# A change to a kernel

A Trainium2 kernel in Tile. Each change is traced through the code before it is run; then its result is given, and at the end why.

## The inputs

The reference program's inputs, by name, type and shape:

~~~text
L0_attn_a_hidden_states: float32 [2, 512, 512]
L0_attn_a_q_codes: int32 [512, 4096]
L0_attn_a_q_scales: float32 [4, 4096]
L0_attn_a_k_codes: int32 [512, 1024]
L0_attn_a_k_scales: float32 [4, 1024]
L0_attn_a_v_codes: int32 [512, 1024]
L0_attn_a_v_scales: float32 [4, 1024]
L0_attn_a_o_codes: int32 [4096, 512]
L0_attn_a_o_scales: float32 [32, 512]
L0_attn_b_Wq: float32 [512, 512]
L0_attn_b_Wk: float32 [512, 128]
L0_attn_b_Wv: float32 [512, 128]
L0_attn_b_Wo: float32 [512, 512]
L0_ffn_gate_w: float32 [8, 512]
L0_ffn_lora_A: float32 [8, 64, 512]
L0_ffn_lora_B: float32 [8, 512, 64]
~~~

## The kernel

This version passes the check below.

~~~python
from contextlib import ExitStack
import numpy as np
import concourse.bass as bass
import concourse.tile as tile
from concourse import mybir
from concourse.bass import ts
from concourse.masks import make_causal_mask, make_identity
from concourse._compat import with_exitstack
F32 = mybir.dt.float32
I32 = mybir.dt.int32
F32R = mybir.dt.float32r
AF = mybir.ActivationFunctionType
ALU = mybir.AluOpType
AX = mybir.AxisListType
PSUM = bass.MemoryType.PSUM
P = 128
B, S, DM = 2, 512, 512
NT = S // P
NC = DM // P
A_NH, A_NKV, A_HD = 32, 8, 128
A_G = A_NH // A_NKV
U = 512
B_NH, B_NKV, B_HD = 32, 8, 16
B_G = B_NH // B_NKV
STRIP = 32
NE, RANK = 8, 64
EPS = 1e-5
MASK = -1e30
@with_exitstack
def kernel_body(
    ctx: ExitStack,
    tc: tile.TileContext,
    x_in: bass.AP,
    q_codes: bass.AP,
    q_scales: bass.AP,
    k_codes: bass.AP,
    k_scales: bass.AP,
    v_codes: bass.AP,
    v_scales: bass.AP,
    o_codes: bass.AP,
    o_scales: bass.AP,
    wq_b: bass.AP,
    wkv_b: bass.AP,
    wo_b: bass.AP,
    gate_w: bass.AP,
    lora_a: bass.AP,
    lora_b: bass.AP,
    rope_a: bass.AP,
    rope_b: bass.AP,
    out: bass.AP,
):
    nc = tc.nc
    const = ctx.enter_context(tc.tile_pool(name="const", bufs=1))
    big = ctx.enter_context(tc.tile_pool(name="big", bufs=2))
    small = ctx.enter_context(tc.tile_pool(name="small", bufs=4))
    x = {}
    def load_x(which, b, pool, tag):
        xb = pool.tile([P, NT, DM], F32, tag=tag, name=f"x_{which}_{b}")
        for t in range(NT):
            nc.sync.dma_start(xb[:, t, :], x_in[b, ts(t, P), :])
            x[b, t] = xb[:, t, :]
    ident = const.tile([P, P], F32, tag="ident", name="ident")
    make_identity(nc, ident)
    mask = const.tile([P, P], F32, tag="mask", name="mask")
    make_causal_mask(nc, mask, MASK)
    tri = const.tile([P, S], F32, tag="tri", name="tri")
    nc.gpsimd.memset(tri[:, : S - P], 0.0)
    nc.gpsimd.tensor_copy(tri[:, S - P :], mask)
    eps = const.tile([P, 1], F32, tag="eps", name="eps")
    nc.gpsimd.memset(eps, EPS)
    root = const.tile([P, 1], F32, tag="root", name="root")
    nc.scalar.activation(root, eps, AF.Sqrt)
    order = const.tile([P, NE], F32, tag="order", name="order")
    for e in range(NE):
        nc.gpsimd.memset(order[:, e : e + 1], float(NE - e))
    def norm_transposed(b, which, pool, tag, take=None):
        var = small.tile([P, NT, 2], F32, tag="mv", name=f"mv_{which}_{b}")
        for t in range(NT):
            st = small.tile([P, 6], F32, tag="st", name=f"st_{which}_{b}_{t}")
            nc.vector.bn_stats(st, x[b, t])
            nc.vector.bn_aggr(var[:, t, :], st)
        std = small.tile([P, NT], F32, tag="std", name=f"std_{which}_{b}")
        nc.scalar.activation(std, var[:, :, 1], AF.Sqrt, bias=eps)
        rstd = small.tile([P, NT], F32, tag="rstd", name=f"rstd_{which}_{b}")
        nc.vector.reciprocal(rstd, std)
        xT = None if take else xtp.tile([P, NC, S], F32, tag="xnT", name=f"xnT_{which}_{b}")
        for t in range(NT):
            xn = x[b, t] if take else lnp.tile([P, DM], F32, tag="xn", name=f"xn_{which}_{b}_{t}")
            nc.vector.tensor_scalar(
                xn, x[b, t], var[:, t, 0:1], rstd[:, t : t + 1], ALU.subtract, ALU.mult
            )
            pt = pool.tile([P, NC, P], F32, tag=tag, name=f"pxT_{which}_{b}_{t}")
            for c in range(NC):
                nc.tensor.transpose(pt[:, c, :], xn[:, ts(c, P)], ident)
            if take:
                take(t, pt)
            else:
                nc.scalar.copy(xT[:, :, ts(t, P)], pt)
        return xT
    homes, banks, lora = {}, [], {}
    def place(kind, shape, name):
        if kind == "bank":
            pool, tag = banks[0]
            banks.append(banks.pop(0))
        else:
            pool, tag = homes[kind]
        return pool.tile(shape, F32, tag=tag, name=name)
    gw = const.tile([P, NC, STRIP], F32, tag="gw", name="gw")
    nc.gpsimd.memset(gw, 0.0)
    fold = const.tile([P, NE], F32, tag="fold", name="fold")
    nc.vector.tensor_reduce(
        fold, ident.rearrange("p (c e) -> p e c", e=STRIP)[:, :NE, :], AX.X, ALU.add
    )
    gate = ctx.enter_context(tc.tile_pool(name="gate", bufs=1))
    def load_lora(pool, tags):
        for k, src in (("a", lora_a), ("b", lora_b)):
            if k in tags:
                lora[k] = pool.tile([P, NC, DM], F32, tag=tags[k], name=f"lora_{k}")
                nc.sync.dma_start(lora[k], src.rearrange("(c p) n -> p c n", p=P))
    def halves(src, hi, lo):
        nc.scalar.copy(hi, src)
        nc.vector.tensor_tensor(lo, src, hi.bitcast(F32), ALU.subtract)
    MM = 0.9
    def norm_parts(b, which):
        var = small.tile([P, NT, 2], F32, tag="mv", name=f"mv_{which}_{b}")
        for t in range(NT):
            st = small.tile([P, 6], F32, tag="st", name=f"st_{which}_{b}_{t}")
            nc.vector.bn_stats(st, x[b, t])
            nc.vector.bn_aggr(var[:, t, :], st)
        std = small.tile([P, NT], F32, tag="std", name=f"std_{which}_{b}")
        nc.scalar.activation(std, var[:, :, 1], AF.Sqrt, bias=eps)
        rstd = small.tile([P, NT], F32, tag="rstd", name=f"rstd_{which}_{b}")
        nc.vector.reciprocal(rstd, std)
        yield 7.0
        xT = place("xT", [P, NC, S], f"xnT_{which}_{b}")
        for t in range(NT):
            xn = place("xn", [P, DM], f"xn_{which}_{b}_{t}")
            nc.vector.tensor_scalar(
                xn, x[b, t], var[:, t, 0:1], rstd[:, t : t + 1], ALU.subtract, ALU.mult
            )
            pt = place("bank", [P, NC, P], f"pxT_{which}_{b}_{t}")
            for c in range(NC):
                nc.tensor.transpose(pt[:, c, :], xn[:, ts(c, P)], ident)
            nc.scalar.copy(xT[:, :, ts(t, P)], pt)
            yield MM
        return xT
    def experts(b, which, store):
        xT = yield from norm_parts(b, which)
        nm = f"{which}_{b}"
        def st(tag, n=1):
            return gate.tile([P, NT, n], F32, tag=tag, name=f"{tag}_{nm}")
        def each(a):
            return a.to_broadcast([P, NT, NE])
        pg = place("bank", [P, S], f"pg_{nm}")
        for c in range(NC):
            nc.tensor.matmul(pg[ts(c, STRIP)], gw[:, c, :], xT[:, c, :], start=True, stop=True)
        shares = place("xn", [P, S], f"shares_{nm}")
        nc.scalar.copy(shares, pg)
        yield MM
        hT = place("hT", [P, NC, S], f"hT_{nm}")
        def ranks(er):
            ph = place("bank", [P, S], f"ph_{nm}_{er}")
            for c in range(NC):
                nc.tensor.matmul(
                    ph, lora["a"][:, c, ts(er, P)], xT[:, c, :], start=(c == 0), stop=(c == NC - 1)
                )
                if c == NC - 1:
                    nc.scalar.copy(hT[:, er, :], ph)
                yield MM
        yield from ranks(0)
        lg = place("bank", [P, NT, NE], f"lg_{nm}")
        for t in range(NT):
            nc.tensor.matmul(lg[:, t, :], shares[:, ts(t, P)], fold, start=True, stop=True)
        mx, pr, den, rden = st("gmx"), st("gp", NE), st("gden"), st("grden")
        nc.vector.tensor_reduce(mx, lg, AX.X, ALU.max)
        nc.vector.tensor_tensor(pr, lg, each(mx), ALU.subtract)
        nc.scalar.activation(pr, pr, AF.Exp)
        nc.vector.tensor_reduce(den, pr, AX.X, ALU.add)
        nc.vector.reciprocal(rden, den)
        nc.vector.tensor_tensor(pr, pr, each(rden), ALU.mult)
        yield MM
        best, hot = [], []
        left = pr
        for n in range(2):
            m, key, km, oh = st(f"m{n}"), st(f"key{n}", NE), st(f"km{n}"), st(f"oh{n}", NE)
            nc.vector.tensor_reduce(m, left, AX.X, ALU.max)
            nc.vector.tensor_tensor(key, left, each(m), ALU.is_equal)
            nc.vector.tensor_tensor(
                key, key, order.unsqueeze(1).to_broadcast([P, NT, NE]), ALU.mult
            )
            nc.vector.tensor_reduce(km, key, AX.X, ALU.max)
            nc.vector.tensor_tensor(oh, key, each(km), ALU.is_equal)
            best.append(m)
            hot.append(oh)
            if n == 0:
                left = st("left", NE)
                nc.vector.scalar_tensor_tensor(left, oh, -2.0, pr, ALU.mult, ALU.add)
        tot, rtot, w = st("tot"), st("rtot"), st("gw", NE)
        nc.vector.tensor_tensor(tot, best[0], best[1], ALU.add)
        nc.vector.reciprocal(rtot, tot)
        nc.vector.tensor_tensor(w, hot[0], hot[1], ALU.add)
        nc.vector.tensor_tensor(w, w, pr, ALU.mult)
        nc.vector.tensor_tensor(w, w, each(rtot), ALU.mult)
        for er in range(1, NC):
            yield from ranks(er)
        for t in range(NT):
            we = place("we", [P, NE, RANK], f"we_{nm}_{t}")
            nc.gpsimd.tensor_copy(we, w[:, t, :].unsqueeze(2).to_broadcast([P, NE, RANK]))
            wef = we.rearrange("p e r -> p (e r)")
            tp = place("bank", [P, NC, P], f"wT_{nm}_{t}")
            for er in range(NC):
                nc.tensor.transpose(tp[:, er, :], wef[:, ts(er, P)], ident)
            part = hT[:, :, ts(t, P)]
            nc.vector.tensor_tensor(part, part, tp, ALU.mult)
            yield MM
        for t in range(NT):
            py = place("bank", [P, DM], f"py_{nm}_{t}")
            for c in range(NC):
                nc.tensor.matmul(
                    py, hT[:, c, ts(t, P)], lora["b"][:, c, :], start=(c == 0), stop=(c == NC - 1)
                )
                if c == NC - 1:
                    nc.vector.tensor_tensor(x[b, t], x[b, t], py, ALU.add)
                    if store:
                        nc.sync.dma_start(out[b, ts(t, P), :], x[b, t])
                yield MM
    with ExitStack() as actx:
        xp = actx.enter_context(tc.tile_pool(name="xa", bufs=1))
        kvp = actx.enter_context(tc.tile_pool(name="kv", bufs=4))
        tabs = actx.enter_context(tc.tile_pool(name="tabs", bufs=1))
        rp = actx.enter_context(tc.tile_pool(name="rope", bufs=2))
        qtp = actx.enter_context(tc.tile_pool(name="qT", bufs=4))
        pp = actx.enter_context(tc.tile_pool(name="p", bufs=2))
        ptp = actx.enter_context(tc.tile_pool(name="pT", bufs=2))
        atp = actx.enter_context(tc.tile_pool(name="attnT", bufs=2))
        accp = actx.enter_context(tc.tile_pool(name="acc", bufs=1))
        wkvp = actx.enter_context(tc.tile_pool(name="wkv", bufs=2))
        wpool = actx.enter_context(tc.tile_pool(name="w", bufs=4))
        ps_tp = actx.enter_context(tc.tile_pool(name="ps_tp", bufs=2, space=PSUM))
        ps_o = actx.enter_context(tc.tile_pool(name="ps_o", bufs=2, space=PSUM))
        ps_mm = actx.enter_context(tc.tile_pool(name="ps_mm", bufs=2, space=PSUM))
        ps_sc = actx.enter_context(tc.tile_pool(name="ps_sc", bufs=2, space=PSUM))
        def own_scales(scales, rows, what):
            sc = rp.tile([P, P], F32, tag="own", name=f"rows_{what}")
            nc.sync.dma_start(sc[:rows], scales.rearrange("u (r d) -> (u r) d", d=P))
            tp = ps_o.tile([P, P], F32, tag="o", name=f"ps_s_{what}")
            nc.tensor.transpose(tp[:, :rows], sc[:rows], ident[:rows, :rows])
            own = tabs.tile([P, P], F32, tag=f"s{what}", name=f"s_{what}")
            nc.vector.tensor_copy(own[:, :rows], tp[:, :rows])
            return own
        def whole(codes, u, what, pool=wpool, gpsimd=False):
            cd = big.tile([P, NC * U], I32, tag="big", name=f"codes_{what}_{u}")
            nc.sync.dma_start(cd, codes[u])
            w = pool.tile([P, NC, U], F32R, tag="w", name=f"w_{what}_{u}")
            wf = w.rearrange("p c n -> p (c n)")
            if gpsimd:
                nc.gpsimd.tensor_scalar(wf, cd, -8.0, 1.0, ALU.add, ALU.mult)
            else:
                nc.scalar.activation(wf, cd, AF.Copy, bias=-8.0)
            return w
        wkv, xh, xl, own = {}, {}, {}, {}
        load_x("a", 0, ptp, "pT")
        own["k"] = own_scales(k_scales, 2 * 4 * NC, "k")
        wkv["k"] = whole(k_codes, 0, "k", wkvp, gpsimd=True)
        own["q"] = own_scales(q_scales, 8 * 4 * NC, "q")
        wq = {0: whole(q_codes, 0, "q")}
        load_x("a", 1, ptp, "pT")
        def two_parts(b):
            xh[b] = xp.tile([P, NC, S], F32R, tag=f"xh{b}", name=f"xh_{b}")
            xl[b] = xp.tile([P, NC, S], F32R, tag=f"xl{b}", name=f"xl_{b}")
            norm_transposed(
                b, "a", ps_tp, "tp",
                lambda t, pt: halves(pt, xh[b][:, :, ts(t, P)], xl[b][:, :, ts(t, P)]),
            )
        two_parts(0)
        tab = tabs.tile([P, 2, S], F32, tag="tab", name="tab")
        nc.sync.dma_start(tab, rope_a)
        own["v"] = own_scales(v_scales, 2 * 4 * NC, "v")
        wkv["v"] = whole(v_codes, 0, "v", wkvp, gpsimd=True)
        two_parts(1)
        so = own_scales(o_scales, A_NH * NC, "o")
        acc = {b: accp.tile([P, NC, S], F32, tag=f"acc{b}", name=f"acc_{b}") for b in range(B)}
        def projected(kind, w, u, h, b, nm):
            r = rp.tile([P, S], F32, tag=f"r{kind}", name=f"r_{nm}")
            for c in range(NC):
                ps = ps_mm.tile([P, S], F32, tag="mm", name=f"ps_{nm}_{c}")
                nc.tensor.matmul(ps, w[:, c, ts(h, A_HD)], xh[b][:, c, :], start=True, stop=False)
                nc.tensor.matmul(ps, w[:, c, ts(h, A_HD)], xl[b][:, c, :], start=False, stop=True)
                n = (u * NC + c) * 4 + h
                s = own[kind][:, n : n + 1]
                if c == 0:
                    nc.scalar.activation(r, ps, AF.Copy, scale=s)
                else:
                    nc.vector.scalar_tensor_tensor(r, ps, s, r, ALU.mult, ALU.add)
                yield
            return r
        def rotated(dst, kind, w, u, h, b, nm):
            r = yield from projected(kind, w, u, h, b, nm)
            rs = rp.tile([P, S], F32, tag=f"rs{kind}", name=f"rs_{nm}")
            nc.vector.tensor_tensor(rs[0:64], r[64:128], tab[64:128, 1, :], ALU.mult)
            nc.vector.tensor_tensor(rs[64:128], r[0:64], tab[0:64, 1, :], ALU.mult)
            nc.gpsimd.tensor_tensor(r, r, tab[:, 0, :], ALU.mult)
            nc.gpsimd.tensor_tensor(dst, r, rs, ALU.add)
            yield
        def values_of(dst, w, u, h, b, nm):
            r = yield from projected("v", w, u, h, b, nm)
            tp = ps_tp.tile([P, NT, P], F32, tag="tp", name=f"tp_{nm}")
            for t in range(NT):
                nc.tensor.transpose(tp[:, t, :], r[:, ts(t, P)], ident)
            nc.scalar.copy(dst, tp)
            yield
        def softmaxed(prs, qT, kT, nm):
            for i in range(NT):
                n = (i + 1) * P
                if i % 2 == 0:
                    den = small.tile([P, 2], F32, tag="den", name=f"den_{nm}_{i}")
                sc = ps_sc.tile([P, S], F32, tag="sc", name=f"sc_{nm}_{i}")
                nc.tensor.matmul(sc[:, :n], qT[:, ts(i, P)], kT[:, :n], start=True, stop=True)
                nmx = small.tile([P, 1], F32, tag="nmx", name=f"nmx_{nm}_{i}")
                nc.vector.tensor_tensor_reduce(
                    sc[:, :n], sc[:, :n], tri[:, S - n :], -(A_HD**-0.5), 3e38,
                    ALU.add, ALU.min, nmx,
                )
                pr = pp.tile([P, n], F32, tag=f"p{i}", name=f"p_{nm}_{i}")
                nc.scalar.activation(
                    pr, sc[:, :n], AF.Exp, bias=nmx, scale=-1.0,
                    accum_out=den[:, i % 2 : i % 2 + 1],
                )
                prs.append(pr)
                if i % 2:
                    rden = small.tile([P, 2], F32, tag="rden", name=f"rden_{nm}_{i}")
                    nc.vector.reciprocal(rden, den)
                    for j in (i - 1, i):
                        nc.gpsimd.tensor_scalar(
                            prs[j], prs[j], rden[:, j % 2 : j % 2 + 1], 1.0, ALU.mult, ALU.mult
                        )
                yield
        def weighted(ah, al, prs, v, nm):
            pT = ptp.tile([P, NT, S], F32, tag="pT", name=f"pT_{nm}")
            for i in range(NT):
                tp = ps_tp.tile([P, NT, P], F32, tag="tp", name=f"tp_{nm}_{i}")
                for j in range(i + 1):
                    nc.tensor.transpose(tp[:, j, :], prs[i][:, ts(j, P)], ident)
                nc.scalar.copy(pT[:, 0 : i + 1, ts(i, P)], tp[:, 0 : i + 1, :])
                yield
            av = ps_tp.tile([P, S], F32, tag="tp", name=f"av_{nm}")
            for j in range(NT):
                nc.tensor.matmul(
                    av[:, j * P :], v[:, j, :], pT[:, j, j * P :], start=(j == 0), stop=(j == NT - 1)
                )
            halves(av, ah, al)
            yield
        def output(w, h, head, b, ah, al, nm):
            for n in range(NC):
                ps = ps_o.tile([P, S], F32, tag="o", name=f"ps_o_{nm}_{n}")
                nc.tensor.matmul(ps, w[:, h, ts(n, P)], ah, start=True, stop=False)
                nc.tensor.matmul(ps, w[:, h, ts(n, P)], al, start=False, stop=True)
                s, to = so[:, head * NC + n : head * NC + n + 1], acc[b][:, n, :]
                if head == 0:
                    nc.scalar.activation(to, ps, AF.Copy, scale=s)
                elif n == 0:
                    part = rp.tile([P, S], F32, tag="part", name=f"part_{nm}")
                    nc.scalar.activation(part, ps, AF.Copy, scale=s)
                    nc.gpsimd.tensor_tensor(to, to, part, ALU.add)
                else:
                    nc.vector.scalar_tensor_tensor(to, ps, s, to, ALU.mult, ALU.add)
                yield
        def in_turn(*stages):
            stages = list(stages)
            while stages:
                stages = [st for st in stages if next(st, stages) is not stages]
        def added(b):
            for t in range(NT):
                tp = place("bank", [P, NC, P], f"px_{b}_{t}")
                for n in range(NC):
                    nc.tensor.transpose(tp[:, n, :], acc[b][:, n, ts(t, P)], ident)
                nc.vector.tensor_tensor(
                    x[b, t], x[b, t], tp.rearrange("p n f -> p (n f)"), ALU.add
                )
                yield
        def paired(stage):
            for _ in range(4):
                next(stage, None)
                next(stage, None)
                yield
        kTs, vs = {}, {}
        def keys_values(g):
            u, h = divmod(g, 4)
            if g == 4:
                wkv["k"] = whole(k_codes, u, "k", wkvp)
                wkv["v"] = whole(v_codes, u, "v", wkvp)
            for b in range(B):
                kTs[g, b] = kvp.tile([P, S], F32, tag="kT", name=f"kT_{g}_{b}")
                vs[g, b] = kvp.tile([P, NT, P], F32, tag="v", name=f"v_{g}_{b}")
                yield from rotated(kTs[g, b], "k", wkv["k"], u, h, b, f"k_{g}_{b}")
                yield from values_of(vs[g, b], wkv["v"], u, h, b, f"v_{g}_{b}")
        def chain(*stages):
            for stage in stages:
                yield from stage
        def some(stage, n):
            for _ in range(n):
                next(stage, None)
                yield
        more = keys_values(0)
        in_turn(some(more, 5))
        units = [(g, b, h) for g in range(A_NKV) for b in range(B) for h in range(A_G)]
        wo, qTs, prs, ats = {}, {}, {}, {}
        for n in range(len(units) + 4):
            turn = []
            def at(lag):
                if 0 <= n - lag < len(units):
                    g, b, h = units[n - lag]
                    return (g, b, h, f"{g}_{b}_{h}")
            if at(3):
                g, b, h, nm = at(3)
                ats[g, b, h] = [
                    atp.tile([P, S], F32R, tag=f"a{k}", name=f"a{k}_{nm}") for k in "hl"
                ]
                turn.append(weighted(*ats[g, b, h], prs.pop((g, b, h)), vs[g, b], nm))
            if at(0):
                g, b, h, nm = at(0)
                if (b, h) == (0, 0):
                    if g:
                        wq[g] = whole(q_codes, g, "q")
                    wo[g] = whole(o_codes, g, "o")
                    after = keys_values(g + 1) if g + 1 < A_NKV else iter(())
                    more = chain(more, after)
                qTs[g, b, h] = qtp.tile([P, S], F32, tag="qT", name=f"qT_{nm}")
                turn.append(rotated(qTs[g, b, h], "q", wq[g], g, h, b, f"q_{nm}"))
            if at(4):
                g, b, h, nm = at(4)
                turn.append(output(wo[g], h, g * A_G + h, b, *ats.pop((g, b, h)), nm))
            if at(2):
                g, b, h, nm = at(2)
                prs[g, b, h] = []
                turn.append(softmaxed(prs[g, b, h], qTs.pop((g, b, h)), kTs[g, b], nm))
            turn.append(some(more, 3 + (units[min(n, 63)][0] == 0)))
            if n == 60:
                nc.sync.dma_start(gw[:, :, :NE], gate_w)
                load_lora(wkvp, {"a": "w", "b": "w"})
                for b in range(B):
                    load_x("r", b, big, "big")
                homes.update(xT=(wpool, "w"), hT=(wpool, "w"), xn=(rp, "rq"), we=(rp, "rsq"))
                banks[:] = [(ps_mm, "mm"), (ps_sc, "sc")]
                early = chain(added(0), experts(0, "f1", False))
            if n >= 64:
                turn.append(paired(early))
            in_turn(*turn)
        in_turn(added(1), early)
    xtp = ctx.enter_context(tc.tile_pool(name="xnT", bufs=2))
    w2 = ctx.enter_context(tc.tile_pool(name="w2", bufs=1))
    load_lora(w2, {"a": "la"})
    wq2 = w2.tile([P, NC, DM], F32, tag="wq2", name="wq2")
    nc.sync.dma_start(wq2, wq_b.rearrange("(c p) n -> p c n", p=P))
    wkv2 = w2.tile([P, NC, 256], F32, tag="wkv2", name="wkv2")
    nc.sync.dma_start(wkv2, wkv_b.rearrange("(c p) n -> p c n", p=P))
    tabb = w2.tile([P, NT, 4, B_HD], F32, tag="tabb", name="tabb")
    nc.sync.dma_start(tabb, rope_b)
    load_lora(w2, {"b": "lb"})
    wo2 = w2.tile([P, NC, DM], F32, tag="wo2", name="wo2")
    for sp in range(4):
        for par in range(2):
            at = sp * STRIP + par * B_HD
            for kh in range(2):
                nc.sync.dma_start(
                    wo2[at : at + B_HD, 2 * kh : 2 * kh + 2, :],
                    wo_b.rearrange("(k s g r d) n -> k s r d g n", k=2, s=4, g=2, r=2)[kh, sp, par],
                )
    HALF = P // 2
    NQ = 5
    qs = [w2.tile([P, 2, S], F32, tag=f"qs{n}", name=f"qs_{n}") for n in range(NQ)]
    ks = [w2.tile([P, 4, S], F32, tag=f"ks{n}", name=f"ks_{n}") for n in range(2)]
    HM = HALF + 2
    mmp = [w2.tile([P, NT, HM], F32R, tag=f"mm{n}", name=f"mm_{n}") for n in range(2)]
    vpads = [
        w2.tile([P, NT, 2, 4, STRIP], F32, tag=f"vpad{n}", name=f"vpad_{n}") for n in range(B)
    ]
    for pad in (*ks, *qs, *vpads, *(mm.bitcast(F32) for mm in mmp)):
        nc.gpsimd.memset(pad, 0.0)
    for pad in ks:
        for sp in range(4):
            at = (1 - sp % 2) * HALF
            nc.gpsimd.memset(pad[at : at + 2, sp, :], -1.0)
    for pad in vpads:
        for t in range(NT):
            for kh in range(2):
                nc.gpsimd.memset(pad[:, t, kh, :, B_HD : B_HD + 1], 1.0)
    temps = ctx.enter_context(tc.tile_pool(name="temps", bufs=4))
    wep = ctx.enter_context(tc.tile_pool(name="we", bufs=2))
    bp = ctx.enter_context(tc.tile_pool(name="b", bufs=1))
    hp = ctx.enter_context(tc.tile_pool(name="hT", bufs=1))
    hlp = ctx.enter_context(tc.tile_pool(name="hl", bufs=1))
    dram = ctx.enter_context(tc.tile_pool(name="dram", bufs=2, space=bass.MemoryType.DRAM))
    ptp = ctx.enter_context(tc.tile_pool(name="pT2", bufs=6))
    ps_x = ctx.enter_context(tc.tile_pool(name="ps_x", bufs=5, space=PSUM))
    ps_n = ctx.enter_context(tc.tile_pool(name="ps_n", bufs=1, space=PSUM))
    ps_f = ctx.enter_context(tc.tile_pool(name="ps_f", bufs=2, space=PSUM))
    homes.update(xT=(xtp, "xnT"), xn=(temps, "t"), hT=(hp, "hT"), we=(wep, "we"))
    ALONE, BESIDE = [(ps_x, "x")], [(ps_f, "f")]
    banks[:] = ALONE
    def rope_heads(ps, nh, t, first, nm):
        hd = B_HD // 2
        src = ps.rearrange("p (h d) -> p h d", d=B_HD)
        rc = temps.tile([P, B_NH, B_HD], F32, tag="t", name=f"rc_{nm}")
        rs = temps.tile([P, B_NH, B_HD], F32, tag="t", name=f"rs_{nm}")
        cos, sin = tabb[:, t, first : first + 1, :], tabb[:, t, first + 1 : first + 2, :]
        nc.vector.tensor_tensor(rc[:, :nh], src, cos.to_broadcast([P, nh, B_HD]), ALU.mult)
        for to, of in ((0, hd), (hd, 0)):
            nc.vector.tensor_tensor(
                rs[:, :nh, to : to + hd],
                src[:, :, of : of + hd],
                sin[:, :, to : to + hd].to_broadcast([P, nh, hd]),
                ALU.mult,
            )
        turned = temps.tile([P, B_NH * B_HD], F32, tag="rot", name=f"rot_{nm}", bufs=2)
        nc.gpsimd.tensor_tensor(
            turned[:, : nh * B_HD].rearrange("p (b d h) -> p b h d", d=B_HD, h=B_NKV),
            rc[:, :nh].rearrange("p (b h) d -> p b h d", h=B_NKV),
            rs[:, :nh].rearrange("p (b h) d -> p b h d", h=B_NKV),
            ALU.add,
        )
        return turned
    qTs, khls = {}, {}
    def projections(b):
        xT = yield from norm_parts(b, "b")
        v = vpads[b]
        khl = khls[b] = bp.tile([P, 2, S], F32R, tag="khl", name=f"khl_{b}")
        def keys_turned(t, rk):
            tp = place("bank", [P, P], f"tpk_{b}_{t}")
            nc.tensor.transpose(tp, rk[:, :P], ident)
            halves(tp, khl[:, 0, ts(t, P)], khl[:, 1, ts(t, P)])
        old = None
        for t in range(NT):
            nm = f"b_{b}_{t}"
            pkv = place("bank", [P, DM], f"pkv_{nm}")
            for c in range(NC):
                nc.tensor.matmul(
                    pkv[:, :256], xT[:, c, ts(t, P)], wkv2[:, c, :], start=(c == 0), stop=(c == NC - 1)
                )
                if c == 1:
                    yield MM
            rk = rope_heads(pkv[:, 0:128], B_NKV, t, 0, f"k{nm}")
            for kh in range(2):
                nc.scalar.copy(
                    v[:, t, kh, :, :B_HD],
                    pkv[:, 128 + kh * 64 : 192 + kh * 64].rearrange("p (s d) -> p s d", d=B_HD),
                )
            if old:
                keys_turned(*old)
            old = t, rk
            yield MM
        qT = qTs[b] = bp.tile([P, NC, S], F32, tag=f"qT{b}", name=f"qT_{b}")
        def queries_turned(t, rq):
            tp = place("bank", [P, NC, P], f"tpq_{b}_{t}")
            for c in range(NC):
                nc.tensor.transpose(tp[:, c, :], rq[:, ts(c, P)], ident)
            nc.scalar.copy(qT[:, :, ts(t, P)], tp)
        for t in range(NT):
            nm = f"b_{b}_{t}"
            pq = place("bank", [P, DM], f"pq_{nm}")
            for c in range(NC):
                nc.tensor.matmul(
                    pq, xT[:, c, ts(t, P)], wq2[:, c, :], start=(c == 0), stop=(c == NC - 1)
                )
                if c == 0 and t == 0:
                    keys_turned(*old)
                if c == NC - 1:
                    rq = rope_heads(pq, B_NH, t, 2, f"q{nm}")
                yield MM
            if t:
                queries_turned(*old)
                yield 0.5
            old = t, rq
        yield 3 * MM
        queries_turned(*old)
    pairs = [
        (b, kh, g, pr) for b in range(B) for kh in range(2) for g in range(B_G) for pr in range(2)
    ]
    STEPS, LEAD, HELD = 3, 8, 1
    mms, nums, oNs, pTs = {}, {}, {}, {}
    dens = {}
    def spread(hl, nm, order):
        to = dram.tile([4, P, S], F32, tag=f"spread{nm[0]}", name=f"spread_{nm}")
        for twice in range(2):
            nc.sync.dma_start(
                to[order[twice]].rearrange("n r s -> r n s"), hl.bitcast(F32)
            )
        return to.rearrange("n (d h) s -> (n d) h s", h=B_NKV)
    kparts, qparts = {}, {}
    def keys_in(b, kh):
        if kh == 0:
            kparts[b] = spread(khls[b], f"k_{b}", (slice(0, 4, 2), slice(1, 4, 2)))
        for h in range(2):
            nc.sync.dma_start(
                ks[kh][ts(h, HALF), h : 4 : 2, :], kparts[b][:, kh * 4 + h : kh * 4 + 4 : 2, :]
            )
    def queries_halved(p):
        b, kh, g, _ = pairs[p]
        hl = hlp.tile([P, 2, S], F32R, tag="hl", name=f"hl_{p}")
        src = qTs[b][:, kh * 2 + g // 2, :]
        nc.scalar.copy(hl[:, 0, :], src)
        nc.gpsimd.tensor_tensor(hl[:, 1, :], src, hl[:, 0, :].bitcast(F32), ALU.subtract)
        to = spread(hl, f"q_{p}", (slice(0, 2), slice(2, 4)))
        for n in range(4):
            qparts[p + n] = to
    def queries_in(p):
        _, _, g, pr = pairs[p]
        of = qparts.pop(p)
        for h in range(2):
            nc.sync.dma_start(qs[p % NQ][ts(h, HALF), h, :], of[:, (g % 2) * 4 + pr * 2 + h, :])
    def maxima():
        for p, (b, kh, g, pr) in enumerate(pairs):
            q, k = qs[p % NQ].bitcast(F32R), ks[kh].bitcast(F32R)
            top = small.tile([P, NT, 2], F32, tag="top", name=f"top_{p}")
            for tiles in ((0, 1), (3,), (2,)):
                sc = [
                    ps_x.tile([P, S], F32, tag="x", name=f"sc_b_{p}_{tiles[0]}_{h}")
                    for h in range(2)
                ]
                parts, at = [], 0
                for i in tiles:
                    n = (i + 1) * P
                    parts += [(i, n, h, sc[h][:, at : at + n]) for h in range(2)]
                    at += n
                for i, n, h, part in parts:
                    rows = ts(h, HALF)
                    nc.tensor.matmul(
                        part, q[rows, h, ts(i, P)], k[rows, pr * 2 + h, :n], start=True, stop=True
                    )
                for i, n, h, part in parts:
                    nc.vector.tensor_tensor_reduce(
                        part, part, tri[:, S - n :], 1.0, -3e38, ALU.add, ALU.max,
                        top[:, i, h : h + 1],
                    )
                if tiles == (2,):
                    mm = mms[p] = mmp[p % len(mmp)]
                    for h in range(2):
                        at = (1 - h) * HALF
                        nc.gpsimd.tensor_copy(mm[:, :, at], top[:, :, h])
                        nc.gpsimd.tensor_tensor(
                            mm[:, :, at + 1], top[:, :, h], mm[:, :, at].bitcast(F32), ALU.subtract
                        )
                yield
    def maxima_in(p):
        mm = mms.pop(p).bitcast(F32)
        tp = ps_x.tile([P, S], F32, tag="x", name=f"tpm_{p}")
        for t in range(NT):
            nc.tensor.transpose(tp[:HM, ts(t, P)], mm[:, t, :], ident)
        for h in range(2):
            rows = slice((1 - h) * HALF, (1 - h) * HALF + 2)
            nc.scalar.copy(qs[p % NQ][rows, h, :].bitcast(F32R), tp[rows, :])
    due = []
    def probabilities():
        for p, (b, kh, g, pr) in enumerate(pairs):
            q, k = qs[p % NQ].bitcast(F32R), ks[kh].bitcast(F32R)
            for tiles in ((0,), (1,), (3, 2)):
                wide = sum(S - j * P for j in tiles)
                for h in range(2):
                    sp = pr * 2 + h
                    st = ps_x.tile([P, S], F32, tag="x", name=f"st_b_{p}_{tiles[0]}_{h}")
                    pT = ptp.tile(
                        [P, wide], F32, tag=f"pT{wide}", name=f"pT_b_{p}_{tiles[0]}_{h}",
                        bufs=5 if wide == S else 8,
                    )
                    at = 0
                    for j in tiles:
                        n = S - j * P
                        nc.tensor.matmul(
                            st[:, at : at + n], k[:, sp, ts(j, P)], q[:, h, j * P :],
                            start=True, stop=True,
                        )
                        pTs[b, kh, g, j, sp] = pT[:, at : at + n]
                        at += n
                    nc.scalar.activation(pT, st[:, :wide], AF.Exp)
                    diag = pT[:, : len(tiles) * P].rearrange("p (m n) -> p m n", n=P)
                    nc.gpsimd.affine_select(
                        diag, diag, [[0, len(tiles)], [1, P]], ALU.is_ge, 0.0,
                        base=0, channel_multiplier=-1,
                    )
                if pr == 1:
                    for j in sorted(tiles):
                        pT4 = [pTs.pop((b, kh, g, j, n)) for n in range(4)]
                        due.append(lambda a=(b, kh, g, j, pT4): weighted_b(*a))
                yield
    def weighted_b(b, kh, g, j, pT):
        first, last = j == 0, j == NT - 1
        if first:
            nums[b, kh, g] = ps_n.tile([P, S], F32, tag="num", name=f"num_b_{b}_{kh}_{g}")
        for sp in range(4):
            nc.tensor.matmul(
                nums[b, kh, g][ts(sp, STRIP), j * P :], vpads[b][:, j, kh, sp, :], pT[sp],
                start=first, stop=last,
            )
        if not last:
            return
        c, par = kh * 2 + g // 2, g % 2
        if par == 0:
            got = oNs[b, c] = bp.tile([P, S], F32, tag="oN", name=f"oN_b_{b}_{c}", bufs=6)
        else:
            got = temps.tile([P, S], F32, tag="t", name=f"o1_b_{b}_{c}")
        nc.scalar.copy(got, nums.pop((b, kh, g)))
        row, pair = (c % 2) * 2 + par, (b, kh)
        if row == 0:
            dens[pair] = bp.tile([P, S], F32, tag=f"dens{kh}", name=f"dens_b_{b}_{kh}")
            nc.gpsimd.memset(dens[pair], 1.0)
        nc.sync.dma_start(dens[pair][row:P:STRIP, :], got[B_HD:P:STRIP, :])
        if par == 1:
            for sp in range(4):
                at = sp * STRIP
                nc.sync.dma_start(oNs[b, c][at + B_HD : at + STRIP, :], got[at : at + B_HD, :])
        if row == 3:
            quotients.append(divided(b, kh))
    quotients, ready = [], set()
    def divided(b, kh):
        for _ in range(2):
            yield MM
        rden = temps.tile([P, S], F32, tag="t", name=f"rden_b_{b}_{kh}")
        for n in range(2):
            part = ts(n, S // 2)
            nc.vector.reciprocal(rden[:, part], dens[b, kh][:, part])
            yield MM
        for n in range(2):
            c = kh * 2 + n
            rb = temps.tile([P, S], F32, tag="t", name=f"rb_b_{b}_{c}")
            nc.vector.stream_shuffle(rb, rden, [n * 2 + par for par in range(2) for _ in range(B_HD)])
            yield MM
            nc.vector.tensor_tensor(oNs[b, c], oNs[b, c], rb, ALU.mult)
            ready.add((b, c))
    def output_b(b, cs):
        while not all((b, c) in ready for c in cs):
            yield MM
        for i in range(NT):
            po = place("bank", [P, DM], f"po_{b}_{i}_{cs[0]}")
            for c in cs:
                nc.tensor.matmul(
                    po, oNs[b, c][:, ts(i, P)], wo2[:, c, :], start=(c == cs[0]), stop=(c == cs[-1])
                )
                if c == cs[-1]:
                    nc.vector.tensor_tensor(x[b, i], x[b, i], po, ALU.add)
                yield MM
    def run(*stages):
        stages = list(stages)
        while stages:
            stages = [st for st in stages if next(st, stages) is not stages]
    def chain(*stages):
        for st in stages:
            yield from st
    def parts(stage, n):
        for _ in range(n):
            next(stage, None)
    later, now = experts(1, "f1", False), projections(0)
    parts(later, 6)
    while next(now, None) is not None:
        parts(now, 1)
        parts(later, 1)
    for kh in range(2):
        keys_in(0, kh)
    queries_halved(0)
    for p in range(2):
        queries_in(p)
    parts(later, 14)
    ms, ps = maxima(), probabilities()
    total = len(pairs) * STEPS
    half = total // 2
    banks[:] = BESIDE
    side = chain(later, projections(1))
    pace, left, col = 1.05, 0.0, 0.0
    for step in range(total + LEAD):
        with tc.manual_schedule(engines={mybir.EngineType.PE}):
            if step == half - 8:
                run(side)
                keys_in(1, 0)
            if step == half - 4:
                side = output_b(0, (0, 1))
                pace, left = 0.38, 0.0
            if step == half + LEAD:
                keys_in(1, 1)
            if step == half + LEAD + 10:
                side = chain(side, output_b(0, (2, 3)), experts(0, "f2", True))
                pace, left = 1.05, 0.0
            if step == total - 6:
                side = chain(output_b(1, (0, 1)), side)
                pace, left = 1.5, 0.0
            quotients[:] = [q for q in quotients if next(q, None) is not None]
            p, at = divmod(step + 4, STEPS)
            if at == 0 and p % 4 == 3 and p + 1 < len(pairs):
                queries_halved(p + 1)
            if at == 0 and 2 <= p < len(pairs):
                queries_in(p)
            p, at = divmod(step - 4, STEPS)
            if at == 0 and 0 <= p < len(pairs):
                maxima_in(p)
            if LEAD <= step:
                next(ps)
            if step < total:
                next(ms)
            col += 2 / 3
            while col >= 1:
                col -= 1
                if len(due) > HELD:
                    due.pop(0)()
            left += pace
            while left > 0:
                got = next(side, None)
                if got is None:
                    left = 0.0
                else:
                    left -= got
    banks[:] = ALONE
    while due:
        due.pop(0)()
    run(*quotients)
    parts(side, 6)
    run(output_b(1, (2, 3)))
    run(side, experts(1, "f2", True))
def _rope_a():
    f4 = np.float32
    inv = (f4(1.0) / f4(10000.0) ** (np.arange(0, A_HD, 2, dtype=f4) / f4(A_HD))).astype(f4)
    f = np.arange(S, dtype=f4)[:, None] * inv[None, :]
    cos, sin = np.cos(f.astype(np.float64)).T, np.sin(f.astype(np.float64)).T
    c, s = np.concatenate([cos, cos]), np.concatenate([sin, -sin])
    return np.ascontiguousarray(np.stack([c, s], axis=1).astype(f4))
def _rope_b():
    f4 = np.float32
    theta, factor, hi, lo, length = f4(500000.0), f4(32.0), f4(4.0), f4(1.0), f4(1024.0)
    idx = np.arange(0, B_HD, 2, dtype=f4) / f4(B_HD)
    freq = (f4(1.0 / (2.0 * np.pi)) * theta ** (-idx)).astype(f4)
    low, high = f4(1.0 / 1024.0), f4(4.0 / 1024.0)
    scaled = np.where(freq < low, freq / factor, freq)
    smooth = np.clip((length * freq - lo) / (hi - lo), f4(0.0), f4(1.0))
    mid = (f4(1.0) - smooth) * (freq / factor) + smooth * freq
    freq = np.where((freq >= low) & (freq <= high), mid, scaled).astype(f4)
    phase = (f4(2.0 * np.pi) * np.arange(S, dtype=f4))[:, None] * freq[None, :]
    cos, sin = np.cos(phase.astype(np.float64)), np.sin(phase.astype(np.float64))
    c, s = np.concatenate([cos, cos], axis=1), np.concatenate([-sin, sin], axis=1)
    scale = B_HD**-0.5
    tab = np.stack([c, s, c * scale, s * scale], axis=1).astype(f4)
    return np.ascontiguousarray(tab.reshape(NT, P, 4, B_HD).transpose(1, 0, 2, 3))
def _codes_in(codes, split):
    a = codes.reshape(NC, P, -1, U)
    if split:
        a = a.reshape(NC, P, -1, 4, A_HD // 2, 2).swapaxes(4, 5)
    return a.reshape(NC, P, -1, U).transpose(2, 1, 0, 3).reshape(-1, P, NC * U)
def _scales_in(scales, split):
    a = scales
    if split:
        a = a.reshape(NC, -1, 4, A_HD // 2, 2).swapaxes(3, 4)
    return a.reshape(NC, -1, U).transpose(1, 0, 2).reshape(-1, NC * U)
def kernel(**inputs):
    import concourse.bacc as _bacc
    from concourse.bass_utils import run_bass_kernel_spmd as _run
    a = {name: np.asarray(v) for name, v in inputs.items()}
    pa, pb, pf = "L0_attn_a_", "L0_attn_b_", "L0_ffn_"
    laid = {"x": a[pa + "hidden_states"]}
    for w in "qkv":
        laid[w + "_codes"] = _codes_in(a[f"{pa}{w}_codes"], w != "v")
        laid[w + "_scales"] = _scales_in(a[f"{pa}{w}_scales"], w != "v")
    laid["o_codes"] = (
        a[pa + "o_codes"].reshape(A_NKV, A_G, P, DM).transpose(0, 2, 1, 3).reshape(A_NKV, P, A_G * DM)
    )
    laid["o_scales"] = a[pa + "o_scales"].reshape(A_NKV, A_G * DM)
    laid["wq_b"] = (
        a[pb + "Wq"].reshape(DM, 2, 4, B_G, B_HD).transpose(0, 1, 3, 2, 4).reshape(DM, DM)
    )
    laid["wkv_b"] = np.concatenate([a[pb + "Wk"], a[pb + "Wv"]], axis=1)
    laid["wo_b"] = a[pb + "Wo"]
    laid["gate_w"] = a[pf + "gate_w"].reshape(NE, NC, P).transpose(2, 1, 0)
    laid["lora_a"] = a[pf + "lora_A"].reshape(NE * RANK, DM).T
    laid["lora_b"] = a[pf + "lora_B"].transpose(0, 2, 1).reshape(NE * RANK, DM)
    laid["rope_a"] = _rope_a()
    laid["rope_b"] = _rope_b()
    nc = _bacc.Bacc("TRN2", target_bir_lowering=False, num_devices=1)
    arrays, args = {}, []
    for name, v in laid.items():
        v = np.ascontiguousarray(v)
        arrays[f"in_{name}_dram"] = v
        args.append(
            nc.dram_tensor(
                f"in_{name}_dram", v.shape, mybir.dt.from_np(v.dtype), kind="ExternalInput"
            ).ap()
        )
    args.append(nc.dram_tensor("out_0_dram", (B, S, DM), F32, kind="ExternalOutput").ap())
    with tile.TileContext(nc) as tc:
        kernel_body(tc, *args)
    r = _run(nc, [arrays], core_ids=[0])
    return r.results[0]["out_0_dram"]
~~~

## The check

Each version is built for the chip and then run in the instruction-level simulator with its race detector on. The run must end, and the outputs must be finite and agree with the reference within bounds. A version can fail by a data race, a semaphore race, a deadlock, NaN or inf, wrong values, a read of memory that it has not written, or a refusal by the build. The simulator fills memory that was never written with NaN and refuses most reads of bytes that still belong to an earlier tile. Tile gives a tile its slot at its first write; tiles of one tag take their slots in the order in which the code first writes them, while other ready work may be reordered; a deadlock over slots is found when the kernel is built.

## Change 1, to the kernel above

~~~diff
--- before.py
+++ after.py
@@ -466,11 +466,10 @@
                     wo2[at : at + B_HD, 2 * kh : 2 * kh + 2, :],
                     wo_b.rearrange("(k s g r d) n -> k s r d g n", k=2, s=4, g=2, r=2)[kh, sp, par],
                 )
-    HALF = P // 2
+    HALF, HM = P // 2, P // 2 + 2
     NQ = 5
     qs = [w2.tile([P, 2, S], F32, tag=f"qs{n}", name=f"qs_{n}") for n in range(NQ)]
     ks = [w2.tile([P, 4, S], F32, tag=f"ks{n}", name=f"ks_{n}") for n in range(2)]
-    HM = HALF + 2
     mmp = [w2.tile([P, NT, HM], F32R, tag=f"mm{n}", name=f"mm_{n}") for n in range(2)]
     vpads = [
         w2.tile([P, NT, 2, 4, STRIP], F32, tag=f"vpad{n}", name=f"vpad_{n}") for n in range(B)
@@ -576,7 +575,7 @@
     pairs = [
         (b, kh, g, pr) for b in range(B) for kh in range(2) for g in range(B_G) for pr in range(2)
     ]
-    STEPS, LEAD, HELD = 3, 8, 1
+    LEAD = 2
     mms, nums, oNs, pTs = {}, {}, {}, {}
     dens = {}
     def spread(hl, nm, order):
@@ -612,35 +611,34 @@
         for p, (b, kh, g, pr) in enumerate(pairs):
             q, k = qs[p % NQ].bitcast(F32R), ks[kh].bitcast(F32R)
             top = small.tile([P, NT, 2], F32, tag="top", name=f"top_{p}")
-            for tiles in ((0, 1), (3,), (2,)):
-                sc = [
-                    ps_x.tile([P, S], F32, tag="x", name=f"sc_b_{p}_{tiles[0]}_{h}")
-                    for h in range(2)
-                ]
-                parts, at = [], 0
-                for i in tiles:
-                    n = (i + 1) * P
-                    parts += [(i, n, h, sc[h][:, at : at + n]) for h in range(2)]
-                    at += n
-                for i, n, h, part in parts:
-                    rows = ts(h, HALF)
-                    nc.tensor.matmul(
-                        part, q[rows, h, ts(i, P)], k[rows, pr * 2 + h, :n], start=True, stop=True
-                    )
-                for i, n, h, part in parts:
-                    nc.vector.tensor_tensor_reduce(
-                        part, part, tri[:, S - n :], 1.0, -3e38, ALU.add, ALU.max,
-                        top[:, i, h : h + 1],
-                    )
-                if tiles == (2,):
-                    mm = mms[p] = mmp[p % len(mmp)]
-                    for h in range(2):
-                        at = (1 - h) * HALF
-                        nc.gpsimd.tensor_copy(mm[:, :, at], top[:, :, h])
-                        nc.gpsimd.tensor_tensor(
-                            mm[:, :, at + 1], top[:, :, h], mm[:, :, at].bitcast(F32), ALU.subtract
-                        )
-                yield
+            one = ps_x.tile([P, 2, 256], F32, tag="x", name=f"sc_b_{p}_1")
+            two = [ps_x.tile([P, S], F32, tag="x", name=f"sc_b_{p}_2_{h}") for h in range(2)]
+            three = [ps_x.tile([P, S], F32, tag="x", name=f"sc_b_{p}_3_{h}") for h in range(2)]
+            parts = []
+            for i in (1, 2, 0, 3):
+                n = (i + 1) * P
+                for h in range(2):
+                    part = {
+                        0: two[h][:, 384:], 1: one[:, h, :], 2: two[h][:, :384], 3: three[h],
+                    }[i]
+                    parts.append((i, n, h, part))
+            for i, n, h, part in parts:
+                rows = ts(h, HALF)
+                nc.tensor.matmul(
+                    part, q[rows, h, ts(i, P)], k[rows, pr * 2 + h, :n], start=True, stop=True
+                )
+            for i, n, h, part in parts:
+                nc.vector.tensor_tensor_reduce(
+                    part, part, tri[:, S - n :], 1.0, -3e38, ALU.add, ALU.max, top[:, i, h : h + 1]
+                )
+            mm = mms[p] = mmp[p % len(mmp)]
+            for h in range(2):
+                at = (1 - h) * HALF
+                nc.gpsimd.tensor_copy(mm[:, :, at], top[:, :, h])
+                nc.gpsimd.tensor_tensor(
+                    mm[:, :, at + 1], top[:, :, h], mm[:, :, at].bitcast(F32), ALU.subtract
+                )
+            yield
     def maxima_in(p):
         mm = mms.pop(p).bitcast(F32)
         tp = ps_x.tile([P, S], F32, tag="x", name=f"tpm_{p}")
@@ -680,7 +678,7 @@
                 if pr == 1:
                     for j in sorted(tiles):
                         pT4 = [pTs.pop((b, kh, g, j, n)) for n in range(4)]
-                        due.append(lambda a=(b, kh, g, j, pT4): weighted_b(*a))
+                        due.append((p + LEAD + 1, (b, kh, g, j, pT4)))
                 yield
     def weighted_b(b, kh, g, j, pT):
         first, last = j == 0, j == NT - 1
@@ -756,59 +754,59 @@
     for kh in range(2):
         keys_in(0, kh)
     queries_halved(0)
-    for p in range(2):
+    for p in range(3):
         queries_in(p)
     parts(later, 14)
     ms, ps = maxima(), probabilities()
-    total = len(pairs) * STEPS
+    total = len(pairs)
     half = total // 2
     banks[:] = BESIDE
     side = chain(later, projections(1))
-    pace, left, col = 1.05, 0.0, 0.0
-    for step in range(total + LEAD):
+    pace, left = 3.2, 0.0
+    def fill(share):
+        nonlocal left
+        left += pace * share
+        while left > 0:
+            got = next(side, None)
+            if got is None:
+                left = 0.0
+            else:
+                left -= got
+    for n in range(total + LEAD):
         with tc.manual_schedule(engines={mybir.EngineType.PE}):
-            if step == half - 8:
+            if n == half - 3:
                 run(side)
                 keys_in(1, 0)
-            if step == half - 4:
+            if n == half - 1:
                 side = output_b(0, (0, 1))
-                pace, left = 0.38, 0.0
-            if step == half + LEAD:
+                pace, left = 1.2, 0.0
+            if n == half + LEAD:
                 keys_in(1, 1)
-            if step == half + LEAD + 10:
+            if n == half + LEAD + 4:
                 side = chain(side, output_b(0, (2, 3)), experts(0, "f2", True))
-                pace, left = 1.05, 0.0
-            if step == total - 6:
+                pace, left = 3.2, 0.0
+            if n == total - 2:
                 side = chain(output_b(1, (0, 1)), side)
-                pace, left = 1.5, 0.0
-            quotients[:] = [q for q in quotients if next(q, None) is not None]
-            p, at = divmod(step + 4, STEPS)
-            if at == 0 and p % 4 == 3 and p + 1 < len(pairs):
-                queries_halved(p + 1)
-            if at == 0 and 2 <= p < len(pairs):
-                queries_in(p)
-            p, at = divmod(step - 4, STEPS)
-            if at == 0 and 0 <= p < len(pairs):
-                maxima_in(p)
-            if LEAD <= step:
-                next(ps)
-            if step < total:
+                pace, left = 4.5, 0.0
+            for _ in range(3):
+                quotients[:] = [q for q in quotients if next(q, None) is not None]
+            if n % 4 == 1 and n + 3 < total:
+                queries_halved(n + 3)
+            if 0 < n and n + 2 < total:
+                queries_in(n + 2)
+            if n < total:
                 next(ms)
-            col += 2 / 3
-            while col >= 1:
-                col -= 1
-                if len(due) > HELD:
-                    due.pop(0)()
-            left += pace
-            while left > 0:
-                got = next(side, None)
-                if got is None:
-                    left = 0.0
-                else:
-                    left -= got
+            while due and due[0][0] <= n:
+                weighted_b(*due.pop(0)[1])
+            for part in range(3):
+                fill(1 / 3)
+                if part == 2 and 1 <= n <= total:
+                    maxima_in(n - 1)
+                if LEAD <= n:
+                    next(ps)
     banks[:] = ALONE
     while due:
-        due.pop(0)()
+        weighted_b(*due.pop(0)[1])
     run(*quotients)
     parts(side, 6)
     run(output_b(1, (2, 3)))
~~~

### Trace

1. The diff, hunk by hunk.
- Hunks 1-2: `HALF, HM` on one line, values 64 and 66 unchanged. `STEPS` and `HELD` go, `LEAD` becomes 2.
- Hunk 3: `maxima` does a whole pair per yield. It takes five `ps_x` tiles of tag "x": `one` [P,2,256], `two[0..1]`, `three[0..1]`.
- Hunk 4: entries of `due` become `(p + LEAD + 1, args)`.
- Hunk 5: three `queries_in` up front. The main loop runs n = 0..33, one pair per trip, with a new order for `queries_*`, `next(ms)`, `weighted_b`, `maxima_in` and `next(ps)`. The new `fill` uses `nonlocal left`.

2. Names and shapes. `left` is bound in `kernel_body` by `pace, left = 3.2, 0.0`, so `nonlocal` resolves. The local list `parts` in `maxima` is local to that generator, and the outer `parts` is untouched. For i=0, n=128 and `two[h][:, 384:]` is 128 wide. For i=1 `one[:, h, :]` is 256 wide, for i=2 it is 384, for i=3 it is 512. `top[:, i, h]` is written for all four i before `mm` reads it. Shapes agree.

3. PSUM slots. `ps_x` has 5 bufs, and `one` is 2×256×4 = 2 KiB, one bank. A pair takes 5 tiles, which is every slot. Does any earlier "x" tile wait on something behind these matmuls? The earlier holders are the `st` tiles, released by their Exp into `pT`, and `tp` of `maxima_in`, released by two scalar copies. The Exp needs a `pT` slot, which step 4 counts.

4. `pT` slots. Per pair, h×tiles gives four tiles of width 512 (`(0,)` and `(3, 2)`, 128+384... checked: S−384 + S−256 = 128+256 = 384). The count is corrected: `(0,)` is 512 wide, `(1,)` is 384 and `(3, 2)` is 384. So each pair takes 2 tiles of `pT512` (bufs 5) and 4 of `pT384` (bufs 8).
- Pair p's probabilities are issued at n = p+2. Pair 0 at n=2 and pair 1 at n=3 hold 4 and 8 tiles, exactly full for `pT384`.
- Their `due` is 1+2+1 = 4. At n=4 the order is `next(ms)`, then `weighted_b` for j=0..3, then `next(ps)` for pair 2.
- The maxima at n=4 need slots of `st` tiles from n=3. Their Exp fits in the 8 slots and does not wait on `weighted_b`. `weighted_b` comes before pair 2's new `pT` writes.
No slot cycle forms, and j runs 0,1,2,3, so `first` opens `nums`.

5. `qs` slots, NQ=5. `queries_in(n+2)` at trip n overwrites the slot of pair n−3, whose probabilities were issued at n−1. `qparts`: `queries_halved(0)` covers 0..3. n=1 gives halved(4) and `queries_in(3)`, n=2 gives `queries_in(4)`. The last halving is n=25, halved(28), and the last load is n=29, pair 31. Every pop finds its entry. Halved(16) at n=13 needs `qTs[1]`, and `run(side)` at `half - 3` = 13 comes earlier in the same trip.

6. `maxima_in(n - 1)` sits at `part == 2`, after two `next(ps)` calls. Is that too late? At trip n those calls serve pair n−2, whose maxima went in at trip n−1. The third call ends at pair n−2's last yield, and pair n−1 starts at n+1. `mmp[p % 2]`: pair n writes at trip n, is read at n+1, and is rewritten at n+2. The order holds, and 3×32 calls over n=2..33 match the 96 yields.

7. `ks` reloads. `keys_in(1, 0)` at n=13 overwrites `ks[0]`. Its last user is pair 7, at n=9, and its next user is pair 16. `keys_in(1, 1)` at n=18 follows pair 15's probabilities at n=17 and precedes pair 24. Both are clear.

8. `output_b` readiness. `row == 3` for (0,0) comes from pair 7, due at 10, and `divided` advances three steps per trip. `output_b` yields `MM` until `ready`, so `fill` ends. For (1,1), pair 31 is due at 34 and is drained by the final `while due`, then `run(*quotients)`. In the tail, (1,0) from pair 23 is due at 26 and ready before n=30. `oN` has bufs 6: the seventh tile, (1,2), is written at n=28 (pair 25) and needs (0,0) released by `output_b(0, (0, 1))`, run from n=15 at pace 1.2. Its 8 yields of 0.9 end by about n=21.

9. The bank of `one`. The list order is i=1 first, with h=0 then h=1:
`nc.tensor.matmul(part, q[rows, h, ts(i, P)], k[rows, pr * 2 + h, :n], start=True, stop=True)` with `rows = ts(h, HALF)`.
- h=0 reads partitions 0-63, which is row tile (0,0), and writes `one[:, 0, :]`, bytes 0-1023 of the bank, on all 128 partitions.
- h=1 reads partitions 64-127, which is row tile (64,0), and writes `one[:, 1, :]`, bytes 1024-2047 of the same bank, on the same four quadrants.
Does anything hold the second matmul until the first has finished? The bytes are disjoint, so there is no data dependency. Tile serializes same-bank accesses of two different engines, but two TensorE instructions get queue order only. The Trainium skill, "TensorE: Matmul & The Clock Gate", states that matmuls in distinct row groups run concurrently and start a few ns apart. The Trainium skill, "PSUM — Partial Sum Buffer", states that different row tiles may not access one bank at the same time, that software must separate them, and that such writes of four or more columns raised the collision error. These are 256 columns each, issued back to back under `manual_schedule` for PE. The removed code gave each h its own tile `sc[h]`, so the two row tiles never met in a bank. The new tile `one` drops that separation, and the conflict is reached at n=0, pair 0.

10. The other new tiles. `two[h]` gets i=2 and i=0 from the same row tile h, in disjoint columns, each with `start=True, stop=True`. The second start clears bits only and nothing accumulates, so the data stays. `three[h]` has one writer. These close on the index `[h]`.

11. Weighing. Slots, names, reloads and orders close in steps 2-8 and 10. The one fault is step 9: two row tiles write one PSUM bank with only queue order between them, on the first trip and for every pair. The builder's checks are not printed, so a refusal at build time cannot be shown from the lines. The forecast is a PSUM bank conflict at `one[:, h, :]`, reported as a data race.

Verdict before the run: it fails with a data race (chance of passing: 14 in 100).

### Result

The version failed with a data race.

~~~text
PsumBankConflict: PSUM bank conflict (core 0): PE WRITE(sc_b_0_1_8459) and the earlier PE WRITE(sc_b_0_1_8459) both use PSUM bank 4, partitions 0-31, and nothing orders them: the earlier instruction is PE instruction #2771 and engine PE is only synchronized with PE instructions through #2756. PSUM collision: two Tensor Engine matmuls from different row tiles (stationary operands at SBUF partitions 0 and 64, tiling mode 64x128) write the same PSUM bank quadrant (partitions 0-127 and 0-127) without ordering. The PE array runs different row tiles of one tiling mode concurrently; on trn2 this is NRT error 1004 (PSUM_COLLISION) at 4 or more fp32 columns per matmul and silently wrong sums at 1-2 columns.
Prior Instruction I-8464 :  PE Matmult wait:S[DMAHW1_49]>=160 out=[dt.float32@sc_b_0_1_8459_set:[[512, 128], [1, 256]]] in=[dt.float32r@ks_0_7999_set:[[2048, 64], [1, 256]], dt.float32r@qs_0_7994_set+128:[[1024, 64], [1, 128]]] start_tensor_calc=True stop_tensor_calc=True tile_size=(64, 128) tile_position=(0, 0)  update:S[PE_49]++1
Current Instruction I-8465 :  PE Matmult wait:S[DMAHW2_49]>=160 out=[dt.float32@sc_b_0_1_8459_set+256:[[512, 128], [1, 256]]] in=[dt.float32r@ks_0_7999_set+131584:[[2048, 64], [1, 256]], dt.float32r@qs_0_7994_set+66176:[[1024, 64], [1, 128]]] start_tensor_calc=True stop_tensor_calc=True tile_size=(64, 128) tile_position=(64, 0)  update:S[PE_49]++1
~~~

## Trying a fix

Step 9 of the trace found this fault: `one` is `sc_b_0_1_8459`, and I-8464 and I-8465 are its matmuls for `h` 0 and 1, from row tiles (0, 0) and (64, 0), with offset 256 inside one bank and no ordering.

~~~diff
--- before.py
+++ after.py
@@ -612,5 +612,5 @@
             q, k = qs[p % NQ].bitcast(F32R), ks[kh].bitcast(F32R)
             top = small.tile([P, NT, 2], F32, tag="top", name=f"top_{p}")
-            one = ps_x.tile([P, 2, 256], F32, tag="x", name=f"sc_b_{p}_1")
+            one = [ps_x.tile([P, 256], F32, tag="x", name=f"sc_b_{p}_1_{h}") for h in range(2)]
             two = [ps_x.tile([P, S], F32, tag="x", name=f"sc_b_{p}_2_{h}") for h in range(2)]
             three = [ps_x.tile([P, S], F32, tag="x", name=f"sc_b_{p}_3_{h}") for h in range(2)]
@@ -620,16 +620,18 @@
                 for h in range(2):
                     part = {
-                        0: two[h][:, 384:], 1: one[:, h, :], 2: two[h][:, :384], 3: three[h],
+                        0: two[h][:, 384:], 1: one[h], 2: two[h][:, :384], 3: three[h],
                     }[i]
                     parts.append((i, n, h, part))
-            for i, n, h, part in parts:
-                rows = ts(h, HALF)
-                nc.tensor.matmul(
-                    part, q[rows, h, ts(i, P)], k[rows, pr * 2 + h, :n], start=True, stop=True
-                )
-            for i, n, h, part in parts:
-                nc.vector.tensor_tensor_reduce(
-                    part, part, tri[:, S - n :], 1.0, -3e38, ALU.add, ALU.max, top[:, i, h : h + 1]
-                )
+            for group in (parts[:6], parts[6:]):
+                for i, n, h, part in group:
+                    rows = ts(h, HALF)
+                    nc.tensor.matmul(
+                        part, q[rows, h, ts(i, P)], k[rows, pr * 2 + h, :n], start=True, stop=True
+                    )
+                for i, n, h, part in group:
+                    nc.vector.tensor_tensor_reduce(
+                        part, part, tri[:, S - n :], 1.0, -3e38, ALU.add, ALU.max,
+                        top[:, i, h : h + 1],
+                    )
             mm = mms[p] = mmp[p % len(mmp)]
             for h in range(2):
~~~

Each row tile now has its own PSUM tile for every score, so two live row tiles never share a bank. A pair needs six tiles against five slots. The first six matmuls use four tiles, and their reductions precede the last two matmuls in the code, so the sixth tile can take a released slot without a cycle. The `pT` counts are unchanged. A later slot or order fault in the new loop remains possible, but none shows in the recount. Chance of passing: 82 in 100.

The patched version passed the check.

The run confirms that one tile per row tile for the i=1 scores closes the conflict and that six tiles a pair build in five slots; the patched version was not run on a chip. The patch cures the fault. It gives up the five-tile packing: the sixth tile waits for a reduction to free a slot. No run tested the grouping of `parts` alone, so its need is unproven. The printed lines show no other place.

## Why change 1 failed

Matmuls from different row tiles of one tiling mode run concurrently and may not write one bank quadrant without ordering, whichever columns they name. The rule is in the message and in the Trainium skill, "PSUM — Partial Sum Buffer", which agree. Before the change `sc[h]` gave each half its own tile. The fault would also appear on a chip (not run): at 256 columns the skill page and the message give error 1004.

The trace in hindsight. The forecast was right, and step 9 decided it. The result settles step 11's doubt: the build did not refuse this version, and no slot deadlock was found at build.

Step 4: "each pair takes 2 tiles of `pT512` (bufs 5) and 4 of `pT384`" stands; its first count was corrected in place.

Step 3 names only the `st` tiles and `tp` as earlier holders of the slots, which is incomplete for the first trips. At n=0 they are the tiles that `place("bank", ...)` took from `ps_x`. At n=1 pair 0's own score tiles are among them, because no `maxima_in` and no `next(ps)` ran at n=0. At n=2 score tiles of pair 1 are still among them.

Step 3 counted five tiles against five slots. The patched version takes six, and it passed too.

To carry over. When a change packs several matmul outputs into one PSUM tile, check the start partition of each matmul's operands: writers from different row tiles of one tiling mode, such as `ts(h, HALF)` at 0 and 64, that write the same quadrants of one bank need separate tiles, or something beyond queue order that makes one wait for the other, even when their columns are disjoint.
